# A change to a kernel

A Trainium2 kernel in raw Bass. Each change is traced through the code before it is run; then its result is given, and at the end why.

## The inputs

From the reference program:

~~~python
kernel_name = 'mk_vit_tower_d1_tok_img512_r4_a8257f'
~~~

The reference program's inputs, by name, type and shape:

~~~text
x: float32 [64, 3, 224, 224]
L0_tok_W: float32 [128, 2352]
L0_tok_b: float32 [128]
L0_tok_class_token: float32 [1, 128]
L0_tok_pos_embed: float32 [65, 128]
L0_attn_w_qkv: float32 [384, 128]
L0_attn_w_agg: float32 [128, 128]
L0_attn_b_agg: float32 [128]
L0_ffn_router_w: float32 [128, 4]
L0_ffn_router_b: float32 [4]
L0_ffn_enc_w1: float32 [4, 128, 256]
L0_ffn_enc_b1: float32 [4, 256]
L0_ffn_enc_w2: float32 [4, 256, 256]
L0_ffn_enc_b2: float32 [4, 256]
L0_ffn_enc_g: float32 [4, 256]
L0_ffn_enc_beta: float32 [4, 256]
L0_ffn_attn_in_w: float32 [4, 256, 768]
L0_ffn_attn_in_b: float32 [4, 768]
L0_ffn_attn_out_w: float32 [4, 256, 256]
L0_ffn_attn_out_b: float32 [4, 256]
L0_ffn_lstm_wi_f: float32 [4, 256, 1024]
L0_ffn_lstm_wh_f: float32 [4, 256, 1024]
L0_ffn_lstm_b_f: float32 [4, 1024]
L0_ffn_lstm_wi_b: float32 [4, 256, 1024]
L0_ffn_lstm_wh_b: float32 [4, 256, 1024]
L0_ffn_lstm_b_b: float32 [4, 1024]
L0_ffn_sig_w1: float32 [4, 512, 256]
L0_ffn_sig_b1: float32 [4, 256]
L0_ffn_sig_w2: float32 [4, 256, 256]
L0_ffn_sig_b2: float32 [4, 256]
L0_ffn_tan_w1: float32 [4, 512, 256]
L0_ffn_tan_b1: float32 [4, 256]
L0_ffn_tan_w2: float32 [4, 256, 256]
L0_ffn_tan_b2: float32 [4, 256]
L0_ffn_dec_w1: float32 [4, 256, 256]
L0_ffn_dec_b1: float32 [4, 256]
L0_ffn_dec_w2: float32 [4, 256, 128]
L0_ffn_dec_b2: float32 [4, 128]
L0_ffn_dec_g: float32 [4, 128]
L0_ffn_dec_beta: float32 [4, 128]
~~~

## The kernel

This version passes the check below. Parts that the changes do not touch are left out, as marked.

~~~python
from contextlib import ExitStack
import concourse.bass as bass
from concourse import mybir
F32 = mybir.dt.float32
F16 = mybir.dt.float16
I32 = mybir.dt.int32
ALU = mybir.AluOpType
ACT = mybir.ActivationFunctionType
AX = mybir.AxisListType
ds = bass.ds
P = 128
IMAGES, CHANNELS, GRID, PATCH = 64, 3, 8, 28
ROWS = CHANNELS * PATCH
SIDE = GRID * PATCH
SEQ = GRID * GRID + 1
TOKENS = IMAGES * SEQ
HID = 128
D = 256
KD = D // P
EXPERTS = 4
HEAD = 16
EPS = 1e-5
BASE = 4
SCALE = HEAD ** -0.5
GROUP = 4
UNIT = GROUP * SEQ
WIDE = 416
WSTEPS = TOKENS // WIDE
# ... lines 29 to 35 stand in the diff
assert WSTEPS * WIDE == TOKENS and (WSTEPS - DEPTH) % RING == 0
def semaphores(nc, ctx, tag=""):
    made = []
    def sem(name):
        made.append(ctx.enter_context(nc.semaphore(tag + name)))
        return made[-1]
    return sem, made
def open_block(nc, ctx, made):
# ... lines 44 to 49 left out
    ctx.callback(clear)
# ... lines 51 to 64 left out
def make_identity(pool, tile, zeroed, done):
    pool.memset(tile[:, :], 0.0).then_inc(zeroed, 1)
    pool.wait_ge(zeroed, BASE + 1)
    pool.affine_select(out=tile[:, :], in_=tile[:, :], compare_op=ALU.not_equal, fill=1.0, base=0,
                       pattern=[[-1, P]], channel_multiplier=1).then_inc(done, 1)
def tokens_stage(nc, ps, io, h0, ident):
    XI = 4
# ... lines 72 to 75 left out
    SPLIT = ((0, 32), (32, 64), (64, ROWS))
# ... lines 77 to 79 left out
        sb = lambda name, shape: ctx.enter_context(nc.sbuf_tensor(name, shape, F32))
        sem, made = semaphores(nc, ctx)
# ... lines 82 to 87 left out
        bias = sb("tok_bias", [P, 1])
# ... lines 89 to 91 left out
        consts, w_in = sem("consts_loaded"), sem("w_loaded")
        id_zero, id_done = sem("id_zeroed"), sem("id_done")
        turned, kept, padded = sem("w_turned"), sem("w_kept"), sem("rows_padded")
        packed_act, packed_dve = sem("packed_by_act"), sem("packed_by_dve")
        summed, stored, cls_done = sem("tok_summed"), sem("tok_stored"), sem("cls_done")
# ... lines 97 to 211 left out
        sb = lambda name, shape: ctx.enter_context(nc.sbuf_tensor(tag + name, shape, F32))
        sem, made = semaphores(nc, ctx, tag)
# ... lines 214 to 223 left out
        inverted, normed, spilled = sem("inverted"), sem("normed"), sem("spilled")
# ... lines 225 to 297 left out
class Attention:
    UNITS = IMAGES // GROUP
    HALF = 4
    CLS = 32
    def __init__(self, nc, ctx, make_sem, tag, C, split=False):
        sb = lambda name, shape, dt=F32: ctx.enter_context(nc.sbuf_tensor(tag + name, shape, dt))
        self.split = split
        self.passes = PASSES if split else ((0, 0),)
        sem = lambda name: make_sem(tag + name)
        self.C, self.NH = C, P // HEAD
        self.steps = GROUP * C
        self.TURN = 3 if self.steps > 4 else 2
        self.WEIGH = self.TURN + 1
# ... lines 311 to 314 left out
        self.km = sb("km", [P, 2, self.NH, SEQ])
        self.qc = sb("qc", [P, 2, GROUP, self.CLS])
        self.v = sb("v", [SEQ, 2 * GROUP, C * 4, 4, HEAD])
        self.p = sb("p", [P, 4, self.HALF + 1, SEQ])
        self.pt = sb("pt", [SEQ, GROUP, C, self.NH, SEQ])
        self.o = sb("o", [P, 2, C, UNIT])
        self.mx = sb("mx", [P, 2, self.HALF + 1])
        self.sm = sb("sm", [P, 4, self.HALF + 1])
        self.ri = sb("ri", [P, 4, self.HALF + 1])
# ... lines 324 to 336 left out
        self.after = [self.order[s * per:(s + 1) * per] for s in range(self.steps)]
    def place(self, s):
        return s % self.steps // self.C, s % self.C
    def slots(self, s):
        return self.HALF + (s % self.steps < self.C)
    def run(self, eng, base, unit):
        unit(base, 0, 0, True, False)
        with eng.Fori(0, self.UNITS // 2 - 1) as i:
            for r in range(2):
                unit(base + i * 2 + 1 + r, i * 2 + 1 + r, 1 - r, False, False)
        unit(base + self.UNITS - 1, self.UNITS - 1, 1, False, True)
    def pool_setup(self, pool):
        pool.memset(self.v[:, :, :, :, :], 0.0).then_inc(self.v_zeroed, 1)
        pool.memset(self.mask[:, :], 1.0).then_inc(self.mask_done, 1)
        pool.wait_ge(self.mask_done, BASE + 1)
        pool.affine_select(out=self.mask[:, :], in_=self.mask[:, :], compare_op=ALU.is_ge, fill=0.0, base=0,
                           pattern=[[-HEAD, self.CLS]], channel_multiplier=1).then_inc(self.mask_done, 1)
        pool.wait_ge(self.mask_done, BASE + 2)
        pool.affine_select(out=self.mask[:, :], in_=self.mask[:, :], compare_op=ALU.is_ge, fill=0.0, base=HEAD - 1,
                           pattern=[[HEAD, self.CLS]], channel_multiplier=-1).then_inc(self.mask_done, 1)
        pool.wait_ge(self.mask_done, BASE + 3)
    def pool_run(self, pool, base):
        C, n, NP = self.C, self.steps, self.pieces
        def mask_keys(unit, par, s, start):
            b, c = self.place(s)
            pool.wait_ge(self.piece_kept, BASE + unit * NP + self.index["k", c] + 1)
            pool.wait_ge(self.scored, BASE + unit * n + (0 if start else s - 1))
            if s < C:
                pool.tensor_tensor(
                    self.qc[:, s % 2],
                    self.q[:, par, c, 0:UNIT:SEQ].unsqueeze(2).broadcast_to([P, GROUP, self.CLS]),
                    self.mask[:, :].unsqueeze(1).broadcast_to([P, GROUP, self.CLS]), ALU.mult).then_inc(self.class_masked, 1)
            pool.tensor_tensor(
                self.km[:, s % 2],
                self.k[:, par, c, b * SEQ:(b + 1) * SEQ].unsqueeze(1).broadcast_to([P, self.NH, SEQ]),
                self.mask[:, 0:self.NH].unsqueeze(2).broadcast_to([P, self.NH, SEQ]), ALU.mult).then_inc(self.keys_masked, 1)
        def norm(unit, s):
            pool.wait_ge(self.inverted, BASE + unit * n + s)
            v, k = (s - 1) % 4, self.slots(s - 1)
            pool.tensor_tensor(self.p[:, v, 0:k], self.p[:, v, 0:k],
                               self.ri[:, v, 0:k].unsqueeze(2).broadcast_to([P, k, SEQ]),
                               ALU.mult).then_inc(self.normed, 1)
        def unit_(unit, at, par, first, last):
            for s in range(n):
                if s + 1 < n:
                    mask_keys(unit, par, s + 1, False)
                elif not last:
                    mask_keys(unit + 1, 1 - par, 0, False)
                if s or not first:
                    norm(unit, s)
        mask_keys(base, 0, 0, True)
        self.run(pool, base, unit_)
        norm(base + self.UNITS, 0)
    def pe_piece(self, pe, ps, w_in, unit, par, idx):
        C = self.C
        kind, m = self.order[idx]
        bank = ps[:, 6 + idx % 2, :]
# ... lines 394 to 435 left out
        def unit_(unit, at, par, first, last):
            issued = 0
            for s in range(n):
                b, c = self.place(s)
                g = unit * n + s
                pe.wait_ge(self.piece_kept, BASE + unit * NP + self.index["q", c] + 1)
                pe.wait_ge(self.keys_masked, BASE + g + 1)
                pe.wait_ge(self.shifted, BASE + unit * n + (max(s - 1, 0) if first else s - 1))
                if s < C:
                    pe.wait_ge(self.class_masked, BASE + unit * C + c + 1)
                    for b_ in range(GROUP):
                        pe.matmul(ps[b_ * self.CLS:(b_ + 1) * self.CLS, s % 2, self.HALF * SEQ:(self.HALF + 1) * SEQ],
                                  self.qc[:, s % 2, b_, :], self.k[:, par, c, b_ * SEQ:(b_ + 1) * SEQ],
                                  start=True, stop=True)
                for a in range(2):
                    mm = pe.matmul(ps[64 * a:64 * a + 64, s % 2, 0:self.HALF * SEQ],
                                   self.q[:, par, c, b * SEQ + 1:(b + 1) * SEQ],
                                   self.km[:, s % 2, self.HALF * a:self.HALF * (a + 1), :], start=True, stop=True)
                mm.then_inc(self.scored, 1)
                behind(unit, par, s, first, (unit + 1) * NP + issued)
                for piece in [] if last else self.after[s]:
                    idx = self.index[piece]
                    issued = idx + 1
                    pe.wait_ge(self.x_copied, BASE + unit + 2)
                    pe.wait_ge(self.piece_kept, BASE + (unit + 1) * NP + idx - 1)
                    pe.wait_ge(self.out_kept, BASE + (unit if first or s >= self.WEIGH else unit - 1) * C)
                    self.pe_piece(pe, ps, w_in, unit + 1, 1 - par, idx)
# ... lines 463 to 480 left out
        src = self.p[:, v % 4]
# ... lines 482 to 502 left out
    def dve_run(self, dve, base, ps, src, extra=None):
# ... lines 504 to 520 left out
        def unit_(unit, at, par, first, last):
            for s in range(n):
                g = unit * n + s
                if s == 0 and not last:
                    take(unit + 1, at + 1, 1 - par, unit)
                dve.wait_ge(self.scored, BASE + g + 1)
                outputs = extra is not None and s == self.steps - 2 and not first
                k = self.slots(s)
                scores = ps[:, s % 2, 0:k * SEQ].rearrange("p (h k) -> p h k", k=SEQ)
                dve.tensor_reduce(self.mx[:, s % 2, 0:k], scores, AX.X, ALU.max).then_inc(self.maxed, 1)
                dve.wait_ge(self.maxed, BASE + g + 1)
                dve.wait_ge(self.turned, BASE + unit * n + (max(s - 3, 0) if first else s - 3))
                dve.tensor_tensor(self.p[:, s % 4, 0:k], scores,
                                  self.mx[:, s % 2, 0:k].unsqueeze(2).broadcast_to([P, k, SEQ]),
                                  ALU.subtract).then_inc(self.shifted, 1)
                if outputs:
                    dve.wait_ge(self.out_kept, BASE + unit * self.C)
                if s or not first:
                    sums(unit, s)
                if outputs:
                    extra(at)
# ... lines 542 to 548 left out
    def act_piece(self, act, ps, bias_q, factor, unit, par, idx):
        C = self.C
        kind, m = self.order[idx]
        act.wait_ge(self.piece_done, BASE + unit * self.pieces + idx + 1)
        bank = ps[:, 6 + idx % 2, :]
# ... lines 554 to 565 left out
    def act_run(self, act, base, ps, bias_q, bias_o, store_o, factor=1.0):
# ... lines 567 to 588 left out
        def unit_(unit, at, par, first, last):
            for s in range(n):
                if s >= self.TURN or not first:
                    keep_turned(unit, s)
                act.wait_ge(self.shifted, BASE + unit * n + s + 1)
                k = self.slots(s)
                act.activation(self.p[:, s % 4, 0:k], self.p[:, s % 4, 0:k], ACT.Exp, scale=SCALE).then_inc(self.exped, 1)
                if s >= self.WEIGH or not first:
                    keep_weighed(unit, par, s)
                if 0 <= s - self.TURN < C:
                    keep_class(unit, s)
                if s == self.WEIGH and not first:
                    outputs(unit, at)
                for piece in [] if last else self.after[s]:
                    self.act_piece(act, ps, bias_q, factor, unit + 1, 1 - par, self.index[piece])
        for idx in range(self.pieces):
            self.act_piece(act, ps, bias_q, factor, base, 0, idx)
        self.run(act, base, unit_)
        end = base + self.UNITS
        for s in range(self.WEIGH):
            if s < self.TURN:
# ... lines 610 to 615 stand in the diff
        sem, made = semaphores(nc, ctx)
        att = Attention(nc, ctx, sem, "a1_", 1)
        rows = sb("a1_rows", [P, 4, HID])
        cols = sb("a1_cols", [P, 4, P])
        bias = sb("a1_bias", [P, 1])
        loaded, turned, kept = sem("a1_loaded"), sem("a1_w_turned"), sem("a1_w_kept")
        block = open_block(nc, ctx, made)
        w_in, w_out = cols[:, 0:3, :].rearrange("p a b -> p (a b)").unsqueeze(1).unsqueeze(1), cols[:, 3:4, :]
        @block.sync
        def _(sp):
            sp.dma_start(rows[:, 0:3, :], io["w_qkv"].rearrange("(a p) d -> p a d", p=P)).then_inc(loaded, 16)
            sp.dma_start(rows[:, 3, :], io["w_agg"]).then_inc(loaded, 16)
            sp.dma_start(bias[:, :], io["b_agg"].rearrange("(p a) -> p a", a=1)).then_inc(loaded, 16)
        @block.gpsimd
        def _(pool):
            att.pool_setup(pool)
# ... lines 632 to 646 left out
        def _(act):
            def store(at, m, bank, b):
# ... lines 649 to 654 left out
        sb = lambda name, shape: ctx.enter_context(nc.sbuf_tensor(name, shape, F32))
        ident = sb("ident", [P, P])
# ... lines 657 to 665 left out
def experts_stage(nc, ps, io, z2_dram, x_dram, peak_dram):
    with ExitStack() as ctx:
        sb = lambda name, shape: ctx.enter_context(nc.sbuf_tensor(name, shape, F32))
        sem, made = semaphores(nc, ctx)
        ident = sb("x_ident", [P, P])
        z = sb("x_z", [P, TOKENS])
        h = sb("x_h", [P, KD, TOKENS])
        xo = sb("x_out", [P, SEQ, KD, IMAGES])
# ... lines 674 to 682 left out
        w_in = ctx.enter_context(nc.sbuf_tensor("w_in", [P, KD, 2, 3 * D], F16))
# ... lines 684 to 690 left out
        factor = sb("x_factor", [P, 1])
        w_out = sb("w_out", [P, KD, D])
# ... lines 693 to 696 left out
        in_b = sb("in_b", [P, 3 * KD])
        out_b = sb("out_b", [P, KD])
        mean = sb("x_mean", [P, P])
        eps = sb("x_eps", [P, 1])
        h1 = sb("x_h1", [P, 2, KD, WIDE])
        hc = sb("x_hc", [P, RING, KD, WIDE])
# ... lines 703 to 709 stand in the diff
            sem("x_" + n) for n in ("gained", "measured", "most_turned", "most_shared", "sizing", "w_high", "w_low")]
        SIZING = 6
# ... lines 712 to 717 left out
        squared, varied, rooted, inverted, h_ready = (sem("x_squared"), sem("x_varied"), sem("x_rooted"),
                                                      sem("x_inverted"), sem("x_h_ready"))
        saved = sem("x_saved")
        block = open_block(nc, ctx, made)
# ... lines 722 to 744 left out
        def _(pool):
            make_identity(pool, ident, id_zero, id_done)
            pool.memset(mean[:, :], 1.0 / D).then_inc(ones, 1)
# ... lines 748 to 751 left out
            att.pool_setup(pool)
            with pool.Fori(0, EXPERTS) as e:
                def body(k, slot, live):
                    par = slot % 2
                    if live(2):
                        pool.wait_ge(inverted, BASE + e * STEPS + k - 1)
                        pool.tensor_tensor(h[:, :, ds((k - 2) * WIDE, WIDE)], hc[:, (slot - 2) % RING],
# ... lines 759 to 765 stand in the diff
            pe.wait_ge(id_done, BASE + 1)
            pe.wait_ge(consts, BASE + 16 * len(VECTORS))
            pe.transpose(ps[:, 0, 0:EXPERTS * NVEC], vec_rows[:, :],
                         ident[0:EXPERTS * NVEC, 0:EXPERTS * NVEC]).then_inc(vec_turned, 1)
            pe.wait_ge(z_in, BASE + 16)
            with pe.Fori(0, EXPERTS) as e:
# ... lines 772 to 776 left out
                for m in range(3 * KD):
                    for k in range(KD):
                        mm = pe.matmul(ps[:, 6, m:m + 1], raw_in[:, k, m * P:(m + 1) * P], vec[:, at + k:at + k + 1],
                                       start=(k == 0), stop=(k == KD - 1))
                mm.then_inc(prep_sums, 1)
                pe.wait_ge(prep_step, BASE + e * PREP + 3)
                for m in range(KD):
                    for k in range(KD):
                        mm = pe.matmul(ps[:, 7, m:m + 1], raw_out[:, k, m * P:(m + 1) * P],
# ... lines 786 to 792 left out
                def body(k, slot, live):
                    par = slot % 2
                    at = e * STEPS + k
                    if live(0):
                        pe.wait_ge(h1_kept, BASE + at * KD)
                        for m in range(KD):
                            pe.matmul(ps[:, m, 0:WIDE], w1[:, m * P:(m + 1) * P], z[:, ds(k * WIDE, WIDE)],
                                      start=True, stop=True).then_inc(h1_done, 1)
                    if live(1):
                        pe.wait_ge(h1_kept, BASE + at * KD)
                        pe.wait_ge(h2_kept, BASE + (at - 1) * KD)
                        for m in range(KD):
                            for kk in range(KD):
                                mm = pe.matmul(ps[:, 2 + m, 0:WIDE], w2[:, kk, m * P:(m + 1) * P], h1[:, 1 - par, kk, :],
                                               start=(kk == 0), stop=(kk == KD - 1))
                            mm.then_inc(h2_done, 1)
                    if live(2):
                        pe.wait_ge(squared, BASE + at - 1)
                        pe.wait_ge(rooted, BASE + at - 2)
                        for kk in range(KD):
                            mm = pe.matmul(ps[:, 4, 0:WIDE], mean[:, :], sq[:, par, kk, :],
                                           start=(kk == 0), stop=(kk == KD - 1))
# ... lines 815 to 821 stand in the diff
            for at, k in VECTORS.values():
                dve.tensor_copy(vec_all[:, :, at:at + k],
                                ps[:, 0, EXPERTS * at:EXPERTS * (at + k)].rearrange("p (e k) -> p e k", k=k)).then_inc(vec_kept, 1)
            dve.wait_ge(vec_kept, BASE + len(VECTORS))
            with dve.Fori(0, EXPERTS) as e:
                V = {name: vec[:, at:at + k] for name, (at, k) in VECTORS.items()}
                b = e * PREP
                dve.wait_ge(att.out_kept, BASE + e * att.UNITS * KD)
                dve.wait_ge(raw_loaded, BASE + (e + 1) * 64)
                dve.tensor_copy(vec[:, :], vec_all[:, ds(e, 1), :].rearrange("p a v -> p (a v)")).then_inc(prep_step, 1)
                dve.tensor_reduce(row_sum[:, :], raw_w2[:, :, :], AX.X, ALU.add).then_inc(prep_step, 1)
                dve.wait_ge(prep_sums, BASE + e * 3 + 2)
                dve.wait_ge(prep_step, BASE + b + 2)
                dve.tensor_tensor(in_b[:, :], ps[:, 6, 0:3 * KD], V["in_b"], ALU.add).then_inc(prep_step, 1)
# ... lines 836 to 850 left out
                dve.tensor_tensor(out_b[:, :], ps[:, 7, 0:KD], V["out_b"], ALU.add).then_inc(prep_step, 1)
# ... lines 852 to 866 left out
                def body(k, slot, live):
                    par = slot % 2
                    at = e * STEPS + k
                    if live(1):
                        if live(RING + 1):
                            dve.wait_ge(h_ready, BASE + at - RING)
                        for m in range(KD):
                            dve.wait_ge(h2_done, BASE + (at - 1) * KD + m + 1)
                            dve.tensor_scalar(hc[:, (slot - 1) % RING, m, :], ps[:, 2 + m, 0:WIDE], b2c[:, m:m + 1], None,
                                              ALU.add).then_inc(h2_kept, 1)
                    if live(2):
# ... lines 878 to 880 left out
                        dve.reciprocal(rs[:, par, :], sd[:, par, :]).then_inc(inverted, 1)
                wide_steps(dve, body)
                dve.wait_ge(w_high, BASE + e + 1)
                for k in range(KD):
                    op = dve.scalar_tensor_tensor(out=w_in[:, k, 1, :], in0=raw_in[:, k, :], scalar=w_scale[:, 0:1],
                                                  in1=w_in[:, k, 0, :], op0=ALU.mult, op1=ALU.subtract)
# ... lines 887 to 896 stand in the diff
                              ("in_b", "attn_in_b"), ("out_b", "attn_out_b")):
                at, k = VECTORS[name]
                act.dma_start(vec_rows[EXPERTS * at:EXPERTS * (at + k), :],
                              io[key].rearrange("e (k p) -> (e k) p", p=P)).then_inc(consts, 16)
            with act.Fori(0, EXPERTS) as e:
                act.wait_ge(prepared, BASE + e + 1)
                at = VECTORS["b1"][0]
                def body(k, slot, live):
                    par = slot % 2
                    at_ = e * STEPS + k
                    if live(0):
                        for m in range(KD):
# ... lines 909 to 911 left out
                            act.activation(h1[:, par, m, :], ps[:, m, 0:WIDE], ACT.Relu,
                                           bias=vec[:, at + m:at + m + 1]).then_inc(h1_kept, 1)
# ... lines 914 to 918 left out
                    if live(2):
                        act.wait_ge(varied, BASE + at_ - 1)
                        if live(4):
                            act.wait_ge(inverted, BASE + at_ - 3)
                        act.activation(sd[:, par, :], ps[:, 4, 0:WIDE], ACT.Sqrt, bias=eps[:, 0:1]).then_inc(rooted, 1)
                wide_steps(act, body)
                act.wait_ge(sizing, BASE + (e + 1) * SIZING)
                act.activation(w_in[:, :, 0, :], raw_in[:, :, :], ACT.Identity, scale=w_scale[:, 0:1]).then_inc(w_high, 1)
                act.wait_ge(saved, BASE + e * 16)
# ... lines 928 to 935 stand in the diff
    COLUMNS = ((0, 0, 2 * D), (2 * D, 3 * D, D), (3 * D, 2 * D, D))
    TRIPS = (SEQ - 1) // 2
    GROUPS = EXPERTS * 2
    MATRICES = GROUPS * 2
    STAGES = 4
    UNITS = IMAGES // GROUP
    with ExitStack() as ctx:
        sb = lambda name, shape, dt=F32: ctx.enter_context(nc.sbuf_tensor(name, shape, dt))
        sem, made = semaphores(nc, ctx)
        ident = sb("l_ident", [P, P])
        ones = sb("l_ones", [3, P])
        peak = sb("l_peak", [P, EXPERTS, UNITS])
        w = sb("l_w", [P, EXPERTS, 2, 2 * KD, 2, G4], F16)
        bias = sb("l_bias", [P, EXPERTS, G4])
        x = sb("l_x", [P, 2, EXPERTS, KD, IMAGES])
# ... lines 951 to 966 left out
        scale = sb("l_scale", [P, GROUPS, 2])
# ... lines 968 to 972 left out
        x_in, x_high, x_low = sem("l_x_in"), sem("l_x_high"), sem("l_x_low")
        measured, most_turned, most_shared, sizing, scaled, w_high, w_low = [
            sem("l_" + n) for n in ("measured", "most_turned", "most_shared", "sizing", "scaled", "w_high", "w_low")]
        summed, biased, gated, ig_done, fc_done, cell_done, squashed, h_done, turned, h_high, h_low = [
            sem("l_" + n) for n in ("summed", "biased", "gated", "ig_done", "fc_done", "cell_done", "squashed",
                                    "h_done", "turned", "h_high", "h_low")]
# ... lines 979 to 1240 left out
def head_stage(nc, ps, io, h1_dram, z2_dram, mem_dram, out):
    TC = 5
    W = TC * IMAGES
    CHUNKS = SEQ // TC
    BLOCKS = -(-W // P)
    WT = BLOCKS * P
    with ExitStack() as ctx:
        sb = lambda name, shape, dt=F32: ctx.enter_context(nc.sbuf_tensor(name, shape, dt))
        sem, made = semaphores(nc, ctx)
        ident = sb("h_ident", [P, P])
        h1 = sb("h_h1", [P, TOKENS])
        z2s = sb("h_z2s", [P, SEQ + 1, IMAGES])
        PLACE, at = {}, 0
# ... lines 1254 to 1259 left out
        NW = len(PLACE)
# ... lines 1261 to 1269 left out
        factor = sb("h_factor", [P, EXPERTS, NW])
# ... lines 1271 to 1319 left out
        out_done, vec_turned, vec_kept = sem("h_out_done"), sem("h_vec_turned"), sem("h_vec_kept")
        block = open_block(nc, ctx, made)
        E = EXPERTS
# ... lines 1323 to 1609 left out
                dve.tensor_reduce(squares[:, :, e], sq[:, :, :], AX.X, ALU.add).then_inc(S["summed"], 1)
# ... lines 1611 to 1634 left out
                dve.tensor_tensor(weight[:, :, :], inverse[:, :, :], share[:, :, :], ALU.mult).then_inc(S["weighed"], 1)
# ... lines 1636 to 1749 left out
def vit_tower(nc, inputs, out):
    first = dict(x="x", tok_W="L0_tok_W", tok_b="L0_tok_b", cls="L0_tok_class_token", pos="L0_tok_pos_embed",
                 w_qkv="L0_attn_w_qkv", w_agg="L0_attn_w_agg", b_agg="L0_attn_b_agg")
    experts = {name[len("L0_ffn_"):]: ap for name, ap in inputs.items() if name.startswith("L0_ffn_")}
    scratch = lambda name, *shape: nc.dram_tensor(name, shape, F32).ap()
# ... lines 1755 to 1757 left out
    peak = scratch("peak_scratch", P, EXPERTS * IMAGES // GROUP)
# ... lines 1759 to 1783 left out
    (shape, dtype), = _OUTS
# ... lines 1785 to 1788 left out
~~~

## The check

Each version is built for the chip and then run in the instruction-level simulator with its race detector on. The run must end, and the outputs must be finite and agree with the reference within bounds. A version can fail by a data race, a semaphore race, a deadlock, NaN or inf, wrong values, a read of memory that it has not written, or a refusal by the build. The simulator fills memory that was never written with NaN and refuses most reads of bytes that still belong to an earlier tile.

## Change 1, to the kernel above

~~~diff
--- before.py
+++ after.py
@@ -29,7 +29,7 @@
 PASSES = ((0, 0), (1, 0), (0, 1))
 TOP = 2.0 ** 13
 TINY = 2.0 ** -50
-NORMED = TOP / 16
+NORMED = TOP / 32
 EXPONENT = 0x7F800000
 DEPTH = 2
 RING = 4
@@ -610,6 +610,367 @@
                 keep_turned(end, s)
             keep_weighed(end, 0, s)
         outputs(end, self.UNITS)
+class ImageAttention:
+    UNITS = IMAGES // GROUP
+    KEYS = SEQ - 1
+    PAIRS = 4
+    CLS = 32
+    TURN, WEIGH, KEEP = 3, 4, 5
+    def __init__(self, nc, ctx, make_sem, tag):
+        sb = lambda name, shape, dt=F32: ctx.enter_context(nc.sbuf_tensor(tag + name, shape, dt))
+        K = self.KEYS
+        self.x0 = sb("x0", [P, 2, KD, IMAGES], F16)
+        self.x32 = sb("x32", [P, KD, GROUP, K])
+        self.x = sb("x", [P, 2, 2, KD, GROUP, K], F16)
+        self.q0 = sb("q0", [P, self.UNITS, KD, GROUP])
+        self.v0 = sb("v0", [P, KD, IMAGES])
+        self.q = sb("q", [P, 2, KD, GROUP, K])
+        self.k = sb("k", [P, 2, KD, GROUP, K])
+        self.km = sb("km", [P, 2, KD, 4, K])
+        self.qc = sb("qc", [P, GROUP, KD, 2, self.CLS])
+        self.v = sb("v", [P, 2 * GROUP, KD, self.PAIRS, 2 * HEAD])
+        self.p = sb("p", [P, 4, 2, 5, SEQ])
+        self.pt = sb("pt", [P, 2 * GROUP, self.PAIRS, 2, SEQ])
+        self.o = sb("o", [P, 2, KD, UNIT])
+        self.mx = sb("mx", [P, 2, 2, 5])
+        self.sm = sb("sm", [P, 4, 2, 5])
+        self.ri = sb("ri", [P, 4, 2, 5])
+        self.mask8 = sb("mask8", [P, 8])
+        self.mask4 = sb("mask4", [P, 4])
+        self.mask_c = sb("mask_c", [P, KD, 2, self.CLS])
+        sem = lambda name: make_sem(tag + name)
+        self.zeroed, self.mask_done, self.cleared = sem("zeroed"), sem("mask_done"), sem("cleared")
+        self.x0_high, self.x0_low, self.first_done, self.first_kept = [
+            sem(n) for n in ("x0_high", "x0_low", "first_done", "first_kept")]
+        self.x_moved, self.x_high, self.x_low = [sem(n) for n in ("x_moved", "x_high", "x_low")]
+        self.q_done, self.q_kept, self.k_done, self.k_kept = [sem(n) for n in ("q_done", "q_kept", "k_done", "k_kept")]
+        self.v_done, self.v_kept, self.out_done, self.out_kept = [
+            sem(n) for n in ("v_done", "v_kept", "out_done", "out_kept")]
+        self.keys_masked, self.class_masked, self.scored, self.maxed, self.shifted, self.exped = [
+            sem(n) for n in ("keys_masked", "class_masked", "scored", "maxed", "shifted", "exped")]
+        self.summed, self.inverted, self.normed, self.turned, self.turn_kept = [
+            sem(n) for n in ("summed", "inverted", "normed", "turned", "turn_kept")]
+        self.class_turned, self.class_kept, self.weighed, self.o_kept = [
+            sem(n) for n in ("class_turned", "class_kept", "weighed", "o_kept")]
+    def run(self, eng, e, unit):
+        n, base = self.UNITS, e * self.UNITS
+        for u in range(4):
+            unit(base + u, u, u % 2, u)
+        with eng.Fori(0, (n - 6) // 2) as i:
+            for r in range(2):
+                unit(base + i * 2 + 4 + r, i * 2 + 4 + r, r, None)
+        for u in range(n - 2, n + 3):
+            unit(base + u, u, u % 2, u)
+    def image_in(self, u, s, lag=0):
+        return u is None or 0 <= GROUP * u + s - lag < IMAGES
+    def unit_in(self, u, ahead=0):
+        return u is None or 0 <= u + ahead < self.UNITS
+    def count(self, unit, u, k):
+        return unit * GROUP + (k if u is None else max(k, -GROUP * u))
+    def slots(self, s):
+        return 5 if s % GROUP == 0 else 4
+    def scores(self, ps, s):
+        k = self.slots(s)
+        return ps[:, 2 * (s % 2):2 * (s % 2) + 2, 0:k * SEQ].rearrange("p r (h k) -> p r h k", k=SEQ)
+    def pool_setup(self, pool):
+        pool.memset(self.v[:, :, :, :, :], 0.0).then_inc(self.zeroed, 1)
+        pool.memset(self.mask_c[:, :, :, :], 0.0).then_inc(self.mask_done, 1)
+        pool.memset(self.mask8[:, :], 1.0).then_inc(self.mask_done, 1)
+        pool.wait_ge(self.mask_done, BASE + 2)
+        pool.affine_select(out=self.mask8[:, :], in_=self.mask8[:, :], compare_op=ALU.is_ge, fill=0.0, base=0,
+                           pattern=[[-HEAD, 8]], channel_multiplier=1).then_inc(self.mask_done, 1)
+        pool.wait_ge(self.mask_done, BASE + 3)
+        pool.affine_select(out=self.mask8[:, :], in_=self.mask8[:, :], compare_op=ALU.is_ge, fill=0.0, base=HEAD - 1,
+                           pattern=[[HEAD, 8]], channel_multiplier=-1).then_inc(self.mask_done, 1)
+        pool.wait_ge(self.mask_done, BASE + 4)
+        pool.tensor_tensor(self.mask4[:, :], self.mask8[:, 0:4], self.mask8[:, 4:8], ALU.add).then_inc(self.mask_done, 1)
+        for c in range(KD):
+            for r in range(2):
+                at = 4 * r + (c ^ r)
+                for i in range(2):
+                    pool.tensor_copy(self.mask_c[:, c, i, at:at + 3:2],
+                                     self.mask8[:, 4 * r + i:4 * r + i + 3:2]).then_inc(self.mask_done, 1)
+        pool.wait_ge(self.mask_done, BASE + 13)
+    def pool_run(self, pool, e):
+        base = e * self.UNITS
+        def mask_keys(unit, par, s, scored):
+            pool.wait_ge(self.k_kept, BASE + unit + 1)
+            pool.wait_ge(self.scored, BASE + scored)
+            pool.tensor_tensor(
+                self.km[:, s % 2],
+                self.k[:, par, :, s, :].unsqueeze(2).broadcast_to([P, KD, 4, self.KEYS]),
+                self.mask4[:, :].unsqueeze(1).unsqueeze(3).broadcast_to([P, KD, 4, self.KEYS]),
+                ALU.mult).then_inc(self.keys_masked, 1)
+        def mask_class(at, scored):
+            pool.wait_ge(self.scored, BASE + scored)
+            pool.tensor_tensor(
+                self.qc[:, :, :, :, :].rearrange("p b c i j -> p b c (i j)"),
+                self.q0[:, ds(at, 1)].rearrange("p u c b -> p b (u c)").unsqueeze(3).broadcast_to(
+                    [P, GROUP, KD, 2 * self.CLS]),
+                self.mask_c[:, :, :, :].rearrange("p c i j -> p c (i j)").unsqueeze(1).broadcast_to(
+                    [P, GROUP, KD, 2 * self.CLS]),
+                ALU.mult).then_inc(self.class_masked, 1)
+        def unit_(unit, at, par, u):
+            for s in range(GROUP):
+                if self.image_in(u, s, -1):
+                    if s + 1 < GROUP:
+                        mask_keys(unit, par, s + 1, self.count(unit, u, s))
+                    else:
+                        mask_keys(unit + 1, 1 - par, 0, self.count(unit, u, s))
+                if s == 1 and self.unit_in(u, 1):
+                    mask_class(at + 1, self.count(unit, u, s))
+                if self.image_in(u, s, 1):
+                    v, k = (s - 1) % 4, self.slots(s - 1)
+                    pool.wait_ge(self.inverted, BASE + self.count(unit, u, s))
+                    pool.tensor_tensor(self.p[:, v, :, 0:k], self.p[:, v, :, 0:k],
+                                       self.ri[:, v, :, 0:k].unsqueeze(3).broadcast_to([P, 2, k, SEQ]),
+                                       ALU.mult).then_inc(self.normed, 1)
+        pool.wait_ge(self.first_kept, BASE + 2 * e + 1)
+        mask_class(0, base * GROUP)
+        mask_keys(base, 0, 0, base * GROUP)
+        self.run(pool, e, unit_)
+    def pe_project(self, pe, bank, w_in, at, x):
+        for k in range(KD):
+            for i, (a, b) in enumerate(PASSES):
+                mm = pe.matmul(bank, w_in[:, k, b, at:at + P], x[:, a, k],
+                               start=(k == 0 and i == 0), stop=(k == KD - 1 and i == len(PASSES) - 1))
+        return mm
+    def pe_queries(self, pe, bank, w_in, par):
+        for m in range(KD):
+            mm = self.pe_project(pe, bank[:, m * 256:(m + 1) * 256], w_in, m * P,
+                                 self.x[:, par].rearrange("p a k b t -> p a k (b t)"))
+        mm.then_inc(self.q_done, 1)
+    def pe_keys(self, pe, bank, w_in, par):
+        for m in range(KD):
+            mm = self.pe_project(pe, bank[:, m * 256:(m + 1) * 256], w_in, D + m * P,
+                                 self.x[:, par].rearrange("p a k b t -> p a k (b t)"))
+        mm.then_inc(self.k_done, 1)
+    def pe_values(self, pe, ps, w_in, par, s):
+        w = w_in[:, :, :, 2 * D:3 * D].rearrange("p k a (g i d) -> p k a i g d", i=2, d=HEAD)
+        for k in range(KD):
+            for n, (a, b) in enumerate(PASSES):
+                for i in range(2):
+                    mm = pe.matmul(ps[64 * i:64 * i + 64, 6, 0:P], self.x[:, par, a, k, s, :], w[:, k, b, i],
+                                   start=(k == 0 and n == 0), stop=(k == KD - 1 and n == len(PASSES) - 1))
+        mm.then_inc(self.v_done, 1)
+    def pe_class(self, pe, ps, par):
+        for i in range(2):
+            for c in range(KD):
+                for b in range(GROUP):
+                    pe.matmul(ps[32 * b:32 * b + 32, i, 4 * SEQ + 1:5 * SEQ], self.qc[:, b, c, i, :], self.k[:, par, c, b, :],
+                              start=(c == 0), stop=(c == KD - 1))
+    def pe_out(self, pe, ps, w_out, par, m):
+        for k in range(KD):
+            mm = pe.matmul(ps[:, 7, 0:UNIT], w_out[:, k, m * P:(m + 1) * P], self.o[:, par, k, :],
+                           start=(k == 0), stop=(k == KD - 1))
+        mm.then_inc(self.out_done, 1)
+    def pe_run(self, pe, e, ps, w_in, w_out, ident):
+        base = e * self.UNITS
+        def unit_(unit, at, par, u):
+            for s in range(GROUP):
+                n = lambda k: self.count(unit, u, s + k)
+                if self.image_in(u, s):
+                    pe.wait_ge(self.q_kept, BASE + unit + 1)
+                    pe.wait_ge(self.keys_masked, BASE + n(1))
+                    pe.wait_ge(self.shifted, BASE + n(-1))
+                    for r in range(2):
+                        for a in range(2):
+                            mm = pe.matmul(pairs(ps[64 * a:64 * a + 64, 2 * (s % 2) + r, 0:4 * SEQ]),
+                                           self.q[64 * r:64 * r + 64, par, a ^ r, s, :],
+                                           self.km[64 * r:64 * r + 64, s % 2, a ^ r].rearrange("p (g h) k -> p g (h k)", h=2),
+                                           start=True, stop=True)
+                    mm.then_inc(self.scored, 1)
+                if self.image_in(u, s, self.TURN):
+                    v = (s - self.TURN) % 4
+                    pe.wait_ge(self.normed, BASE + n(1 - self.TURN))
+                    pe.wait_ge(self.turn_kept, BASE + n(-self.TURN))
+                    for h in range(self.PAIRS):
+                        mm = pe.transpose(ps[:, 4, h * P:(h + 1) * P],
+                                          pairs(self.p[:, v, h // 2, 0:4].rearrange("p h k -> p (h k)"))[:, h % 2], ident[:, :])
+                    mm.then_inc(self.turned, 1)
+                if self.image_in(u, s, self.WEIGH):
+                    v = (par if s >= self.WEIGH else 1 - par) * GROUP + (s - self.WEIGH) % GROUP
+                    pe.wait_ge(self.turn_kept, BASE + n(1 - self.WEIGH))
+                    pe.wait_ge(self.v_kept, BASE + n(1 - self.WEIGH))
+                    pe.wait_ge(self.o_kept, BASE + n(-self.WEIGH))
+                    if s == 0:
+                        pe.wait_ge(self.class_kept, BASE + unit)
+                    for c in range(KD):
+                        for h in range(self.PAIRS):
+                            mm = pe.matmul(ps[32 * h:32 * h + 32, 5, c * SEQ:(c + 1) * SEQ], self.v[:, v, c, h, :],
+                                           self.pt[:, v, h, c ^ (h // 2), :], start=True, stop=True)
+                    mm.then_inc(self.weighed, 1)
+                if s == 3 and self.unit_in(u):
+                    for i in range(2):
+                        mm = pe.matmul(ps[64 * i:64 * i + 64, 5, 256:256 + P], self.p[:, 0, i, 4, 1:SEQ], ident[:, :],
+                                       start=True, stop=True)
+                    mm.then_inc(self.class_turned, 1)
+                if s == 3 and self.unit_in(u, 1):
+                    pe.wait_ge(self.class_masked, BASE + unit + 2)
+                    pe.wait_ge(self.k_kept, BASE + unit + 2)
+                    pe.wait_ge(self.shifted, BASE + n(0))
+                    self.pe_class(pe, ps, 1 - par)
+                if self.image_in(u, s):
+                    pe.wait_ge(self.v_kept, BASE + n(0))
+                    self.pe_values(pe, ps, w_in, par, s)
+                if s == 0 and self.unit_in(u, -2):
+                    pe.wait_ge(self.o_kept, BASE + (unit - 1) * GROUP)
+                    pe.wait_ge(self.out_kept, BASE + (unit - 2) * KD)
+                    self.pe_out(pe, ps, w_out, par, 0)
+                if s == 1 and self.unit_in(u, 1):
+                    if self.unit_in(u, -2):
+                        pe.wait_ge(self.out_kept, BASE + (unit - 2) * KD + 1)
+                    pe.wait_ge(self.x_low, BASE + unit + 2)
+                    self.pe_keys(pe, ps[:, 7, :], w_in, 1 - par)
+                if s == 2 and self.unit_in(u, 1):
+                    pe.wait_ge(self.k_kept, BASE + unit + 2)
+                    self.pe_queries(pe, ps[:, 7, :], w_in, 1 - par)
+                if s == 3 and self.unit_in(u, -2):
+                    if self.unit_in(u, 1):
+                        pe.wait_ge(self.q_kept, BASE + unit + 2)
+                    pe.wait_ge(self.out_kept, BASE + (unit - 2) * KD + 1)
+                    self.pe_out(pe, ps, w_out, par, 1)
+        def pairs(row):
+            return row.rearrange("p (g x) -> p g x", g=2)[:, :, 1:2 * SEQ - 1]
+        pe.wait_ge(self.x0_low, BASE + e + 1)
+        for j, at in enumerate((0, P, 2 * D, 2 * D + P)):
+            mm = self.pe_project(pe, ps[:, 7, j * IMAGES:(j + 1) * IMAGES], w_in, at, self.x0[:, :, :, :])
+        mm.then_inc(self.first_done, 1)
+        pe.wait_ge(self.x_low, BASE + base + 1)
+        self.pe_keys(pe, ps[:, 6, :], w_in, 0)
+        self.pe_queries(pe, ps[:, 5, :], w_in, 0)
+        pe.wait_ge(self.class_masked, BASE + base + 1)
+        pe.wait_ge(self.k_kept, BASE + base + 1)
+        pe.wait_ge(self.cleared, BASE + 3 * (e + 1))
+        self.pe_class(pe, ps, 0)
+        self.run(pe, e, unit_)
+    def dve_move(self, dve, src, unit, at):
+        dve.wait_ge(self.x_low, BASE + unit)
+        now = src[:, :, ds(at * UNIT, UNIT)].rearrange("p c (b t) -> p c b t", t=SEQ)
+        dve.tensor_tensor(self.x32[:, :, :, :], now[:, :, :, 1:SEQ],
+                          now[:, :, :, 0:1].broadcast_to([P, KD, GROUP, self.KEYS]), ALU.subtract).then_inc(self.x_moved, 1)
+    def dve_split(self, dve, unit, par, done):
+        dve.wait_ge(self.x_moved, BASE + unit + 1)
+        dve.wait_ge(self.v_done, BASE + done)
+        dve.tensor_scalar(self.x[:, par, 0], self.x32[:, :, :, :], NORMED, None, ALU.mult).then_inc(self.x_high, 1)
+        dve.wait_ge(self.x_high, BASE + unit + 1)
+        dve.scalar_tensor_tensor(out=self.x[:, par, 1], in0=self.x32[:, :, :, :], scalar=NORMED, in1=self.x[:, par, 0],
+                                 op0=ALU.mult, op1=ALU.subtract).then_inc(self.x_low, 1)
+    def dve_queries(self, dve, bank, factor, unit, at, par):
+        dve.wait_ge(self.q_done, BASE + unit + 1)
+        dve.scalar_tensor_tensor(
+            out=self.q[:, par].rearrange("p c b t -> p (c b) t"), in0=bank.rearrange("p (g t) -> p g t", t=self.KEYS),
+            scalar=factor, in1=self.q0[:, ds(at, 1)].rearrange("p u c b -> p (u c b)").unsqueeze(2).broadcast_to(
+                [P, KD * GROUP, self.KEYS]),
+            op0=ALU.mult, op1=ALU.add).then_inc(self.q_kept, 1)
+    def dve_run(self, dve, e, ps, src, factor, largest):
+        base = e * self.UNITS
+        def unit_(unit, at, par, u):
+            for s in range(GROUP):
+                n = lambda k: self.count(unit, u, s + k)
+                if self.image_in(u, s, self.KEEP):
+                    b = (s - self.KEEP) % GROUP
+                    opar = par if s == 0 else 1 - par
+                    back = at * GROUP + (s - self.KEEP)
+                    dve.wait_ge(self.weighed, BASE + n(1 - self.KEEP))
+                    if s == 0:
+                        dve.wait_ge(self.class_kept, BASE + unit)
+                    if s == 1 and self.unit_in(u, -3):
+                        dve.wait_ge(self.out_done, BASE + (unit - 2) * KD)
+                    dve.tensor_tensor(self.o[:, opar, :, b * SEQ:(b + 1) * SEQ],
+                                      ps[:, 5, 0:KD * SEQ].rearrange("p (c q) -> p c q", c=KD),
+                                      self.v0[:, :, ds(back, 1)].broadcast_to([P, KD, SEQ]),
+                                      ALU.add).then_inc(self.o_kept, 1)
+                if s == 3 and self.unit_in(u, 1):
+                    self.dve_queries(dve, ps[:, 7, :], factor, unit + 1, at + 1, 1 - par)
+                if self.image_in(u, s):
+                    k, v, now = self.slots(s), s % 4, self.scores(ps, s)
+                    dve.wait_ge(self.scored, BASE + n(1))
+                    dve.tensor_reduce(self.mx[:, s % 2, :, 0:k], now, AX.X, ALU.max).then_inc(self.maxed, 1)
+                    dve.wait_ge(self.maxed, BASE + n(1))
+                    dve.wait_ge(self.turned, BASE + n(-3))
+                    if s == 0:
+                        dve.wait_ge(self.class_turned, BASE + unit)
+                    dve.tensor_tensor(self.p[:, v, :, 0:k], now,
+                                      self.mx[:, s % 2, :, 0:k].unsqueeze(3).broadcast_to([P, 2, k, SEQ]),
+                                      ALU.subtract).then_inc(self.shifted, 1)
+                if self.image_in(u, s, 1):
+                    k, v = self.slots(s - 1), (s - 1) % 4
+                    dve.wait_ge(self.exped, BASE + n(0))
+                    dve.tensor_reduce(self.sm[:, v, :, 0:k], self.p[:, v, :, 0:k], AX.X, ALU.add).then_inc(self.summed, 1)
+                    dve.wait_ge(self.summed, BASE + n(0))
+                    dve.reciprocal(self.ri[:, v, :, 0:k], self.sm[:, v, :, 0:k]).then_inc(self.inverted, 1)
+                if s == 0 and self.unit_in(u, 1):
+                    self.dve_split(dve, unit + 1, 1 - par, self.count(unit, u, 0))
+                if s == 1 and self.unit_in(u, -3):
+                    dve.wait_ge(self.out_kept, BASE + (unit - 2) * KD)
+                    largest(at - 3)
+                if s == 2 and self.unit_in(u, 2):
+                    self.dve_move(dve, src, unit + 2, at + 2)
+        dve.wait_ge(self.out_kept, BASE + base * KD)
+        for lo, hi in ((0, 1), (2 * SEQ - 1, 2 * SEQ + 1), (4 * SEQ - 1, 4 * SEQ + 1)):
+            dve.memset(ps[:, 0:4, lo:hi], 0.0).then_inc(self.cleared, 1)
+        first = src[:, :, :].rearrange("p c (b t) -> p c b t", t=SEQ)[:, :, :, 0]
+        dve.tensor_scalar(self.x0[:, 0], first, NORMED, None, ALU.mult).then_inc(self.x0_high, 1)
+        dve.wait_ge(self.x0_high, BASE + e + 1)
+        dve.scalar_tensor_tensor(out=self.x0[:, 1], in0=first, scalar=NORMED, in1=self.x0[:, 0],
+                                 op0=ALU.mult, op1=ALU.subtract).then_inc(self.x0_low, 1)
+        self.dve_move(dve, src, base, 0)
+        self.dve_split(dve, base, 0, base * GROUP)
+        self.dve_move(dve, src, base + 1, 1)
+        dve.wait_ge(self.first_kept, BASE + 2 * e + 2)
+        self.dve_queries(dve, ps[:, 5, :], factor, base, 0, 0)
+        self.run(dve, e, unit_)
+    def act_keys(self, act, bank, factor, unit, par):
+        act.wait_ge(self.k_done, BASE + unit + 1)
+        act.activation(self.k[:, par], bank.rearrange("p (c b t) -> p c b t", c=KD, b=GROUP),
+                       ACT.Identity, scale=factor).then_inc(self.k_kept, 1)
+    def act_run(self, act, e, ps, bias_q, bias_o, store_o, factor):
+        base = e * self.UNITS
+        def keep_out(unit, at, m):
+            act.wait_ge(self.out_done, BASE + unit * KD + m + 1)
+            store_o(at, m, ps[:, 7, 0:UNIT], bias_o[:, m:m + 1]).then_inc(self.out_kept, 1)
+        def unit_(unit, at, par, u):
+            for s in range(GROUP):
+                n = lambda k: self.count(unit, u, s + k)
+                if s == 0 and self.unit_in(u, -3):
+                    keep_out(unit - 3, at - 3, 1)
+                if s == 1 and self.unit_in(u, -2):
+                    keep_out(unit - 2, at - 2, 0)
+                if s == 2 and self.unit_in(u, 1):
+                    self.act_keys(act, ps[:, 7, :], factor, unit + 1, 1 - par)
+                if self.image_in(u, s, 1):
+                    v = (par if s >= 1 else 1 - par) * GROUP + (s - 1) % GROUP
+                    act.wait_ge(self.v_done, BASE + n(0))
+                    for i in range(2):
+                        op = act.activation(
+                            self.v[64 * i:64 * i + 64, v, :, :, HEAD * i:HEAD * (i + 1)].rearrange("p c h d -> p (c h) d"),
+                            ps[64 * i:64 * i + 64, 6, 0:P].rearrange("p (g d) -> p g d", d=HEAD),
+                            ACT.Identity, scale=factor[64 * i:64 * i + 64])
+                    op.then_inc(self.v_kept, 1)
+                if self.image_in(u, s, self.TURN):
+                    v = (par if s >= self.TURN else 1 - par) * GROUP + (s - self.TURN) % GROUP
+                    act.wait_ge(self.turned, BASE + n(1 - self.TURN))
+                    act.copy(self.pt[:, v, :, :, 1:SEQ].rearrange("p h a q -> p (h a) q"),
+                             ps[:, 4, :].rearrange("p (g q) -> p g q", q=self.KEYS)).then_inc(self.turn_kept, 1)
+                if s == 3 and self.unit_in(u):
+                    act.wait_ge(self.class_turned, BASE + unit + 1)
+                    act.copy(self.pt[:, par * GROUP:(par + 1) * GROUP, :, :, 0].rearrange("p b h a -> p b (h a)"),
+                             ps[:, 5, 256:256 + P].rearrange("p (b j) -> p b j", b=GROUP)[:, :, 0:8]).then_inc(self.class_kept, 1)
+                if self.image_in(u, s):
+                    k = self.slots(s)
+                    act.wait_ge(self.shifted, BASE + n(1))
+                    act.activation(self.p[:, s % 4, :, 0:k], self.p[:, s % 4, :, 0:k], ACT.Exp,
+                                   scale=SCALE).then_inc(self.exped, 1)
+        act.wait_ge(self.first_done, BASE + e + 1)
+        for c in range(KD):
+            op = act.activation(self.q0[:, :, c, :], ps[:, 7, c * IMAGES:(c + 1) * IMAGES].rearrange("p (u b) -> p u b", b=GROUP), ACT.Identity,
+                                bias=bias_q[:, c:c + 1], scale=factor)
+        op.then_inc(self.first_kept, 1)
+        act.activation(self.v0[:, :, :].rearrange("p c b -> p (c b)"), ps[:, 7, 2 * IMAGES:4 * IMAGES], ACT.Identity,
+                       scale=factor).then_inc(self.first_kept, 1)
+        self.act_keys(act, ps[:, 6, :], factor, base, 0)
+        self.run(act, e, unit_)
 def first_attention_stage(nc, ps, io, z, out, ident):
     with ExitStack() as ctx:
         sb = lambda name, shape: ctx.enter_context(nc.sbuf_tensor(name, shape, F32))
@@ -703,7 +1064,7 @@
         sq = sb("x_sq", [P, 2, KD, WIDE])
         sd = sb("x_sd", [P, 2, WIDE])
         rs = sb("x_rs", [P, 2, WIDE])
-        att = Attention(nc, ctx, sem, "ax_", KD, split=True)
+        att = ImageAttention(nc, ctx, sem, "ax_")
         peak = sb("x_peak", [P, EXPERTS * att.UNITS])
         peaked = sem("x_peaked")
         gained, measured, most_turned, most_shared, sizing, w_high, w_low = [
@@ -759,7 +1120,7 @@
                                            rs[:, par, :].unsqueeze(1).broadcast_to([P, KD, WIDE]),
                                            ALU.mult).then_inc(h_ready, 1)
                 wide_steps(pool, body)
-                att.pool_run(pool, e * att.UNITS)
+                att.pool_run(pool, e)
         @block.tensor
         def _(pe):
             pe.wait_ge(ones, BASE + 3)
@@ -815,7 +1176,7 @@
                         mm.then_inc(varied, 1)
                 wide_steps(pe, body)
                 pe.wait_ge(w_low, BASE + e + 1)
-                att.pe_run(pe, e * att.UNITS, ps, w_in, w_out, ident)
+                att.pe_run(pe, e, ps, w_in, w_out, ident)
         @block.vector
         def _(dve):
             dve.wait_ge(vec_turned, BASE + 1)
@@ -887,10 +1248,10 @@
                 op.then_inc(w_low, 1)
                 dve.wait_ge(h_ready, BASE + (e + 1) * STEPS)
                 def largest(at):
-                    dve.tensor_reduce(peak[:, ds(e * att.UNITS + at - 1, 1)],
-                                      xo[:, :, :, ds((at - 1) * GROUP, GROUP)].rearrange("p t k b -> p (t k) b"),
+                    dve.tensor_reduce(peak[:, ds(e * att.UNITS + at, 1)],
+                                      xo[:, :, :, ds(at * GROUP, GROUP)].rearrange("p t k b -> p (t k) b"),
                                       AX.XY, ALU.max, apply_absolute_value=True).then_inc(peaked, 1)
-                att.dve_run(dve, e * att.UNITS, ps, h, largest)
+                att.dve_run(dve, e, ps, h, factor[:, 0:1], largest)
         @block.scalar
         def _(act):
             for name, key in (("b1", "enc_b1"), ("b2", "enc_b2"), ("g", "enc_g"), ("beta", "enc_beta"),
@@ -928,8 +1289,8 @@
                 def store(at, m, bank, b):
                     dst = xo[:, :, m, ds(at * GROUP, GROUP)].rearrange("p t b -> p b t")
                     return act.activation(dst, bank.rearrange("p (b t) -> p b t", t=SEQ), ACT.Identity, bias=b)
-                act.wait_ge(att.v_zeroed, BASE + 1)
-                att.act_run(act, e * att.UNITS, ps, in_b, out_b, store, factor[:, 0:1])
+                act.wait_ge(att.zeroed, BASE + 1)
+                att.act_run(act, e, ps, in_b, out_b, store, factor[:, 0:1])
 def lstm_stage(nc, ps, io, x_dram, peak_dram, mem_dram):
     HALF = IMAGES
     G4 = 4 * D
~~~

### Trace

**Step 1, the hunks in order.**
- `NORMED = TOP / 32` halves a scaling constant.
- New class `ImageAttention`: SBUF x0, x32, x, q0, v0, q, k, km, qc, v, p, pt, o, mx, sm, ri and masks. PSUM banks 0–3 hold scores, 4 transposes, 5 weighed output and class transposes, 6 values, 7 projections and output. About thirty semaphores.
- `att = ImageAttention(nc, ctx, sem, "ax_")` replaces the old object.
- `pool_run`, `pe_run`, `dve_run` and `act_run` now take `e`.
- `largest` indexes by `at` instead of `at - 1`.
- ACT waits on `att.zeroed`.

**Step 2, NORMED.** The change fits the new inputs: `x32` is a difference of two tokens, so its magnitude can reach twice that of one token, and halving the factor keeps the same f16 range. The lines that form `factor` are left out, so the descale cannot be read.

**Step 3, the loop skeleton.** `run` has n = 16. It unrolls u = 0..3, runs a Fori of (16-6)//2 = 5 trips covering 4..13, then unrolls u = 14..18. Parity is u % 2 in the ends and r in the loop, and 4 + 2i is even, so they agree. `count` gives 4*unit + k, clipped at the front of an expert only. Images total 64 per expert, so counters of images advance by 64 and those of units by 16.

**Step 4, score layout.** One bank row of 4*65 = 260 columns is cut by `pairs` into two runs of 128, columns 1..128 and 131..258. Columns 0, 129, 130, 259, 260 stay as pads, and the three memsets over (0,1), (129,131), (259,261) write exactly these in banks 0–3. Does a later `start=True` wipe them? The Trainium skill's PSUM page says `first_mm` clears bits over the bank, not data, so the zeros remain.

**Step 5, row tiles.** Score matmuls use partitions 64r for operands and bank `2 * (s % 2) + r`. The PSUM page warns against different row tiles in one bank; here each r has its own bank, and the two `a` halves lie in different quadrants.

**Step 6, head indexing.** Chunk is a^r; the pair h = 2r+g covers heads 4r+2g+i. `pt[:, v, h, c ^ (h // 2), :]` picks a = c^r, matching. Class columns: `at = 4 * r + (c ^ r)` with step 2 gives j = 4r+2g+a, that is 2h+a, which ACT copies as (h a). mask_done counts 2+1+1+1+8 = 13, as waited.

**Step 7, bank 5.** PE at s=3 weighs an image, then writes class transposes at columns 256..383 while DVE could read columns 0..129 of that image. DVE takes this image one step later, at s=0, after `dve.wait_ge(self.class_kept, BASE + unit)`. ACT's copy increments class_kept after reading, so neither the PE write nor the ACT read meets the DVE read. PE also waits class_kept at s=0 before weighing. This closes the conflict in the steady units; the count itself needs a check in the tail.

**Step 8, class_kept counted in the tail.** Is the value waited always produced? The only increment is ACT's, under `if s == 3 and self.unit_in(u):`, once per unit for u = 0..15. After expert 0 the total is BASE + 16.

The DVE wait stands under `if self.image_in(u, s, self.KEEP):` with KEEP = 5, at s == 0:
- u = 1: image 4-5 = -1, not in.
- u = 2: image 3, waits BASE+2. Units 0 and 1 provide it.
- u = 10: image 35, waits BASE+10, provided by units 0..9.
- u = 16: image 59, waits BASE+16, provided by unit 15.
- u = 17: 68-5 = 63, and 0 <= 63 < 64 holds, so the branch is entered. It waits BASE+17.

At u = 16 the ACT test `unit_in(16)` is 0 <= 16 < 16, false, so no copy and no increment occur. The seventeenth can come only from unit 0 of expert 1.

**Step 9, can expert 1 supply it?** ACT's class copy for expert 1 needs class_turned from PE, which needs scores, which need DVE's `shifted`, `x0_low` and `x_low` for e = 1. DVE is in program order and sits at u = 17 of expert 0. Other engines stop too: PE at u = 17, s = 0 waits `o_kept` for (unit-1)*GROUP = 64 images, and image 63's `o_kept` increment is exactly the DVE instruction behind the blocked wait. ACT at u = 17, s = 1 then waits out_done. Nothing breaks the circle. PE's own class_kept wait is under lag WEIGH = 4, whose last s = 0 use is u = 16, image 60, value 16, which is met. Thus only the DVE line overshoots.

**Step 10, remaining places, briefly.**
- Bank 7: each writer waits for the previous reader. `k_kept` precedes the queries, `q_kept` the m=1 output, and `out_kept` the next. The initial v0 read is covered by `first_kept` 2e+2 through q_kept.
- Bank 6: `pe_values` waits `v_kept` n(0); the initial key read by ACT is covered by `k_kept` before `pe_class`.
- qc has a single buffer; `mask_class` at s == 1 waits for scored of image 0, issued after the earlier `pe_class`.
- p slot 0: DVE waits `turned` n(-3) and `class_turned` unit before overwriting.
- k and q pairs: the next write follows k_done or q_done from PE, whose queue earlier waited keys_masked.
- `largest(at - 3)` waits `out_kept` (unit-2)*KD, covering both halves of unit-3.
- Pool touches SBUF only; f16 matmul operands pair x with w_in. The new tensors come to about 62 KB per partition, replacing a similar amount; the full total cannot be formed because allocation lines are left out.

**Step 11, weighing.** No earlier race or refusal appears in the printed lines. The DVE wait for class_kept at BASE+17 in unit 17 of expert 0 is unsatisfiable on every schedule. The forecast is that the run stalls there, with PE waiting on o_kept and ACT on out_done.

Verdict before the run: it deadlocks (chance of passing: 4 in 100).

### Result

The version deadlocked.

~~~text
DeadlockException: Deadlock detected!
simulate(): machine quiescent with 7 timeline(s) still parked — deadlock:
  Core 0: DVE waits for ACT, ACT waits for PE, PE waits for DVE.
  The program has branches, so an instruction said to be still to come may never run.
  Core 0: DVE is stuck at I-6466 (TensorTensor, kernel.py:880): ax_class_kept (Sem192) is 20 and must be >= 21. ACT I-6757 (TensorCopy, kernel.py:958) adds 1 on each pass of its loop, and ACT is stuck in that loop at I-7279; 7 more instructions would add to it.
  Core 0: ACT is stuck at I-7279 (Activation, kernel.py:1291): ax_out_done (Sem178) is 34 and must be >= 35. PE I-3945 (Matmult, kernel.py:764) adds 1 on each pass of its loop, and PE is stuck in that loop at I-11927; 15 more instructions would add to it.
  Core 0: PE is stuck at I-11927 (FusedRegOps, just before kernel.py:764): ax_o_kept (Sem194) is 67 and must be >= 68. DVE I-5729 (TensorTensor, kernel.py:880) adds 1 on each pass of its loop, and DVE is stuck in that loop at I-6466; 31 more instructions would add to it.
  Core 0: SP is stuck at I-11864 (FusedRegOps, just before kernel.py:1093): ax_out_kept (Sem179) is 34 and must be >= 36. ACT I-6836 (Activation, kernel.py:1291) adds 1 on each pass of its loop, and ACT is stuck in that loop at I-7279; 15 more instructions would add to it.
  Core 0: PL is stuck at I-11866 (FusedRegOps, just before kernel.py:1119): x_inverted (Sem221) is 14 and must be >= 15. DVE I-5508 (Reciprocal, kernel.py:1242) adds 1 on each pass of its loop, and DVE is stuck in that loop at I-6466; 5 more instructions would a
~~~

## Trying a fix

Steps 8 and 9 found this fault: the message's DVE stop, with ax_class_kept at 20 and 21 wanted, is BASE + 17 against 16 class copies. The ax_o_kept 67 of 68 and ax_out_done 34 of 35 lines match their circle. The repair must skip that wait when unit u - 1 does not exist.

~~~diff
--- before.py
+++ after.py
@@ -874,5 +874,5 @@
                     back = at * GROUP + (s - self.KEEP)
                     dve.wait_ge(self.weighed, BASE + n(1 - self.KEEP))
-                    if s == 0:
+                    if s == 0 and self.unit_in(u, -1):
                         dve.wait_ge(self.class_kept, BASE + unit)
                     if s == 1 and self.unit_in(u, -3):
~~~

The wait now stands for u = 2 to 16 and for the loop, and falls away only at u = 17, where no class transpose follows the last one already waited for at u = 16. Bank 5 therefore stays ordered, and image 63 releases o_kept, out_done and out_kept. The remaining waits at the expert boundary recount as met. The risk is a fault not yet reached: wrong values from NORMED in left-out scaling lines, or a race from expert 1 onward. Chance of passing: 85 in 100.

The patched version passed the check.

The pass confirms that the last wait was the fault and that NORMED and expert 1 onward, the risks of the forecast, do no harm within the bounds; the patched version was not run on a chip. The patch cures the fault and gives up no overlap and no part of the change. "The repair must skip that wait" is too strong: capping its count at 16 units per expert would serve as well.

## Why change 1 failed

The rule comes from the code: a wait may ask for no more than the increments that can come before it. Before the change, `run` in `Attention` called `unit_` for the 16 real units only, and ACT drained the rest after it in a separate loop over `WEIGH`. The new `run` sends the drain through `unit_` up to u = 18, so each guard has to end its own wait. A chip would hang too (not run): the Trainium skill's page on debugging hangs lists unsatisfiable semaphore waits as a cause.

The trace in hindsight. The verdict before the run was right. Step 8 decided it, by comparing the image guard on the DVE wait with the unit guard on ACT's increment at u = 17, and step 9 closed the circle. Step 2 and the "similar amount" of space in step 10 rested on left-out lines. The failing run stopped before any output, so it said nothing of the values; the patched version ran to the end and agreed with the reference within the bounds, which bears out the score layout, the head indexing and the bank order as far as the check sees them.

To carry over. When a software pipeline drains, compare each wait's guard and count with the guard of its increment in every tail unit. A wait guarded by a lagged image and counted by unit can ask for one more than the units that exist.
